# Fast-path layer-norm bias moved from VectorE to ScalarE, with a double-buffered FFN sum and reordered tile schedules

A Trainium2 kernel in raw Bass, reviewed for correctness before it was run.

## The reference

~~~python
import numpy as np
import jax
import jax.numpy as jnp
def _softmax(x, axis=-1):
    return jax.nn.softmax(x, axis=axis)
def _gelu(x):
    return jax.nn.gelu(x, approximate=True)
def _silu(x):
    return jax.nn.silu(x)
def _sigmoid(x):
    return jax.nn.sigmoid(x)
def _layernorm(x, axis=-1, eps=1e-05):
    m = jnp.mean(x, axis=axis, keepdims=True)
    v = jnp.var(x, axis=axis, keepdims=True)
    return (x - m) / jnp.sqrt(v + eps)
def _scatter_add(tgt, idx, src, axis=0):
    return tgt.at[idx].add(src)
def _segment_sum(src, seg, n):
    return jax.ops.segment_sum(src, seg, n)
kernel_name = 'mk_seq_postln_d1_jaxref_r4_f0de2a'
def setup_inputs(seed: int=0):
    np.random.seed(seed)
    _w = jnp.asarray
    def _L0_attn_setup():
        import jax, jax.numpy as jnp
        import numpy as np
        B, T, C = (4, 512, 256)
        H = 16
        D = C // H
        EPS = 1e-05
        def _rwkv_scan(r, k, v, w):
            b, t, c = r.shape
            wh = w.reshape(H, D)
            def split(u):
                return u.reshape(b, t, H, D).transpose(1, 0, 2, 3)
            rT, kT, vT = (split(r), split(k), split(v))
            def step(state, inp):
                kt, vt, rt = inp
                state = state * wh[None, :, :, None] + kt[..., :, None] * vt[..., None, :]
                out = jnp.einsum('bhij,bhj->bhi', state, rt)
                return (state, out)
            state0 = jnp.zeros((b, H, D, D), r.dtype)
            _, outs = jax.lax.scan(step, state0, (kT, vT, rT))
            return outs.transpose(1, 0, 2, 3).reshape(b, t, c)
        key = jax.random.key(seed)
        ks = jax.random.split(key, 14)
        std = 1.0 / np.sqrt(C)
        inp = {'x': jax.random.normal(ks[0], (B, T, C), jnp.float32), 'time_decay': jax.random.uniform(ks[1], (C,), jnp.float32, -0.1, -0.01), 'time_mix_k': jax.random.uniform(ks[2], (C,), jnp.float32, -0.1, 0.1), 'time_mix_v': jax.random.uniform(ks[3], (C,), jnp.float32, -0.1, 0.1), 'time_mix_r': jax.random.uniform(ks[4], (C,), jnp.float32, -0.1, 0.1), 'time_mix_g': jax.random.uniform(ks[5], (C,), jnp.float32, -0.1, 0.1), 'W_r': jax.random.normal(ks[6], (C, C), jnp.float32) * std, 'W_k': jax.random.normal(ks[7], (C, C), jnp.float32) * std, 'W_v': jax.random.normal(ks[8], (C, C), jnp.float32) * std, 'W_g': jax.random.normal(ks[9], (C, C), jnp.float32) * std, 'W_o': jax.random.normal(ks[10], (C, C), jnp.float32) * std, 'ln_gamma': jnp.ones((C,), jnp.float32), 'ln_beta': jnp.zeros((C,), jnp.float32)}
        return inp
    _L0_attn_in = _L0_attn_setup()
    def _L0_ffn_setup():
        import jax, jax.numpy as jnp
        import numpy as np
        BLOCK = 16
        _GRID = jnp.array([0.0, 0.5, 1.0, 1.5, 2.0, 3.0, 4.0, 6.0], dtype=jnp.float32)
        _MID = jnp.array([0.25, 0.75, 1.25, 1.75, 2.5, 3.5, 5.0], dtype=jnp.float32)
        def fp4_quant_dequant(x):
            shape = x.shape
            xb = x.reshape(shape[:-1] + (shape[-1] // BLOCK, BLOCK))
            scale = jnp.max(jnp.abs(xb), axis=-1, keepdims=True) / 6.0
            scale = jnp.maximum(scale, jnp.float32(1e-12))
            xn = xb / scale
            idx = jnp.searchsorted(_MID, jnp.abs(xn))
            q = _GRID[idx] * jnp.sign(xn) * scale
            return q.reshape(shape)
        def fp4_linear(x, w):
            xq = fp4_quant_dequant(x)
            wq = fp4_quant_dequant(w)
            return jnp.einsum('bsk,nk->bsn', xq, wq)
        key = jax.random.key(seed)
        k1, k2, k3, k4 = jax.random.split(key, 4)
        H, I = (256, 704)
        x = jax.random.normal(k1, (4, 1024, H), dtype=jnp.float32)
        w_gate = jax.random.normal(k2, (I, H), dtype=jnp.float32) * 0.02
        w_up = jax.random.normal(k3, (I, H), dtype=jnp.float32) * 0.02
        w_down = jax.random.normal(k4, (H, I), dtype=jnp.float32) * 0.02
        return {'x': x, 'w_gate': w_gate, 'w_up': w_up, 'w_down': w_down}
    _L0_ffn_in = _L0_ffn_setup()
    _d = {'L0_attn_x': _L0_attn_in['x'], 'L0_attn_time_decay': _L0_attn_in['time_decay'], 'L0_attn_time_mix_k': _L0_attn_in['time_mix_k'], 'L0_attn_time_mix_v': _L0_attn_in['time_mix_v'], 'L0_attn_time_mix_r': _L0_attn_in['time_mix_r'], 'L0_attn_time_mix_g': _L0_attn_in['time_mix_g'], 'L0_attn_W_r': _L0_attn_in['W_r'], 'L0_attn_W_k': _L0_attn_in['W_k'], 'L0_attn_W_v': _L0_attn_in['W_v'], 'L0_attn_W_g': _L0_attn_in['W_g'], 'L0_attn_W_o': _L0_attn_in['W_o'], 'L0_attn_ln_gamma': _L0_attn_in['ln_gamma'], 'L0_attn_ln_beta': _L0_attn_in['ln_beta'], 'L0_ffn_w_gate': _L0_ffn_in['w_gate'], 'L0_ffn_w_up': _L0_ffn_in['w_up'], 'L0_ffn_w_down': _L0_ffn_in['w_down']}
    _x0 = _d['L0_attn_x']
    _d['L0_attn_x'] = jax.random.normal(jax.random.fold_in(jax.random.key(seed), 1), (4, 1024, 256), dtype=_x0.dtype)
    del _x0
    return _d
def reference(L0_attn_x, L0_attn_time_decay, L0_attn_time_mix_k, L0_attn_time_mix_v, L0_attn_time_mix_r, L0_attn_time_mix_g, L0_attn_W_r, L0_attn_W_k, L0_attn_W_v, L0_attn_W_g, L0_attn_W_o, L0_attn_ln_gamma, L0_attn_ln_beta, L0_ffn_w_gate, L0_ffn_w_up, L0_ffn_w_down):
    def _L0_attn_ref(x, time_decay, time_mix_k, time_mix_v, time_mix_r, time_mix_g, W_r, W_k, W_v, W_g, W_o, ln_gamma, ln_beta):
        import jax, jax.numpy as jnp
        import numpy as np
        B, T, C = (4, 512, 256)
        H = 16
        D = C // H
        EPS = 1e-05
        def _rwkv_scan(r, k, v, w):
            b, t, c = r.shape
            wh = w.reshape(H, D)
            def split(u):
                return u.reshape(b, t, H, D).transpose(1, 0, 2, 3)
            rT, kT, vT = (split(r), split(k), split(v))
            def step(state, inp):
                kt, vt, rt = inp
                state = state * wh[None, :, :, None] + kt[..., :, None] * vt[..., None, :]
                out = jnp.einsum('bhij,bhj->bhi', state, rt)
                return (state, out)
            state0 = jnp.zeros((b, H, D, D), r.dtype)
            _, outs = jax.lax.scan(step, state0, (kT, vT, rT))
            return outs.transpose(1, 0, 2, 3).reshape(b, t, c)
        xx = jnp.concatenate([x[:, 1:2, :], x[:, :-1, :]], axis=1) - x
        xk = x + xx * time_mix_k
        xv = x + xx * time_mix_v
        xr = x + xx * time_mix_r
        xg = x + xx * time_mix_g
        r = xr @ W_r.T
        k = xk @ W_k.T
        v = xv @ W_v.T
        g = jax.nn.sigmoid(xg @ W_g.T)
        w = jnp.exp(-jnp.exp(time_decay))
        attn = _rwkv_scan(r, k, v, w)
        y = attn * g @ W_o.T
        mu = jnp.mean(y, axis=-1, keepdims=True)
        var = jnp.mean(jnp.square(y - mu), axis=-1, keepdims=True)
        return (y - mu) / jnp.sqrt(var + EPS) * ln_gamma + ln_beta
    def _L0_ffn_ref(x, w_gate, w_up, w_down):
        import jax, jax.numpy as jnp
        import numpy as np
        BLOCK = 16
        _GRID = jnp.array([0.0, 0.5, 1.0, 1.5, 2.0, 3.0, 4.0, 6.0], dtype=jnp.float32)
        _MID = jnp.array([0.25, 0.75, 1.25, 1.75, 2.5, 3.5, 5.0], dtype=jnp.float32)
        def fp4_quant_dequant(x):
            shape = x.shape
            xb = x.reshape(shape[:-1] + (shape[-1] // BLOCK, BLOCK))
            scale = jnp.max(jnp.abs(xb), axis=-1, keepdims=True) / 6.0
            scale = jnp.maximum(scale, jnp.float32(1e-12))
            xn = xb / scale
            idx = jnp.searchsorted(_MID, jnp.abs(xn))
            q = _GRID[idx] * jnp.sign(xn) * scale
            return q.reshape(shape)
        def fp4_linear(x, w):
            xq = fp4_quant_dequant(x)
            wq = fp4_quant_dequant(w)
            return jnp.einsum('bsk,nk->bsn', xq, wq)
        gate = fp4_linear(x, w_gate)
        y = fp4_linear(x, w_up)
        h = jax.nn.silu(gate) * y
        return fp4_linear(h, w_down)
    x = L0_attn_x
    x = _layernorm(x + _L0_attn_ref(x, L0_attn_time_decay, L0_attn_time_mix_k, L0_attn_time_mix_v, L0_attn_time_mix_r, L0_attn_time_mix_g, L0_attn_W_r, L0_attn_W_k, L0_attn_W_v, L0_attn_W_g, L0_attn_W_o, L0_attn_ln_gamma, L0_attn_ln_beta), axis=-1)
    x = _layernorm(x + _L0_ffn_ref(x, L0_ffn_w_gate, L0_ffn_w_up, L0_ffn_w_down), axis=-1)
    return x
_drawn_inputs = setup_inputs
def setup_inputs(seed=0):
    import zlib
    import numpy as np
    out = dict(_drawn_inputs(seed))
    spreads = {'L0_attn_ln_gamma': (1.0, 0.2), 'L0_attn_ln_beta': (0.0, 0.1)}
    factors = {'L0_attn_time_decay': 5.845}
    for name, (base, spread) in spreads.items():
        noise = np.random.default_rng([zlib.crc32(name.encode()), seed]).standard_normal(out[name].shape)
        drawn = base * np.exp(spread * noise) if base else spread * noise
        out[name] = jnp.asarray(drawn.astype(out[name].dtype))
    for name, factor in factors.items():
        out[name] = (out[name] * factor).astype(out[name].dtype)
    return out
~~~

## The kernel before

This version passed the check below.

Parts that the change does not touch are left out, as marked.

~~~python
from contextlib import ExitStack
import concourse.bass as bass
from concourse import mybir
F32 = mybir.dt.float32
F32R = mybir.dt.float32r
I32 = mybir.dt.int32
ALU = mybir.AluOpType
ACT = mybir.ActivationFunctionType
AX = mybir.AxisListType
P = 128
B, T, C = 4, 1024, 256
HEADS, D = 16, 16
HID = 704
BLK = 16
KC = C // P
TPB = T // P
MID = P // 2 - 1
NH = (HID + P - 1) // P
HPAD = NH * P
HH = HID // 2
QUADS = HEADS // 4
EPS = 1e-5
TWO_UP = 0x40800000
ROUND_UP = 0x0B400000
ROUND = 1.5 * 2.0 ** 22
BELOW = 1.0 - 2.0 ** -23
R, V, G, K = range(4)
XR = 8
SAFE_DECAY = 1.0
SCAN = 6
LAG_MAX = 7
DEEP = 4
NT = B * TPB
TAB, LN, LN2, QN = 12, 8, 4, 7
N1, N2, N3 = 5, 4, 5
COPY_ORDER = (0, 1, 3, 2)
class Tile:
    def __init__(self, b, c, back=0):
        self.b, self.c, self.back = b, c, back
    def count(self, per_tile, more):
        value = self.affine(per_tile * TPB, per_tile * self.c + more)
        return min(value, per_tile * B * TPB) if isinstance(value, int) else value
    def first(self):
        return isinstance(self.b, int) and self.b == 0 and self.c == 0
    def affine(self, per_batch, more):
        return self.b * per_batch + (more + per_batch * self.back)
def wait(eng, sem, value):
    if isinstance(value, int) and value <= 0:
        return
    eng.wait_ge(sem, value)
def tile_at(b, c):
    def tile(lag):
# ... lines 53 to 57 left out
def run_tiles(eng, step, early=None):
    for c in range(TPB):
        step(tile_at(0, c))
        if early and c == 0:
            early()
    with eng.Fori(1, B) as b:
# ... lines 64 to 67 left out
def live(n):
    return 0 <= n < NT
def need(eng, sem, tiles, per=1, more=0):
    wait(eng, sem, per * min(tiles, NT) + (more if tiles < NT else 0))
def either_path(eng, flag, run):
    too_fast = eng.value_load(flag[0:1, 0:1], min_val=0, max_val=1)
# ... lines 74 to 77 left out
def build(nc, x, time_decay, mix_k, mix_v, mix_r, mix_g, w_r, w_k, w_v, w_g, w_o, gamma, beta,
          w_gate, w_up, w_down, out):
    with ExitStack() as ctx:
        def sb(name, shape, dt=F32):
            return ctx.enter_context(nc.sbuf_tensor(name, shape, dt))[:]
        def sem(name):
            return ctx.enter_context(nc.semaphore(name))
        psum = ctx.enter_context(nc.psum_tensor("psum", [P, 8 * 512], F32))[:]
# ... lines 86 to 91 left out
        down_bank = (B_S0, B_UP, B_S1)
        s_bank = (B_PA, B_PB, B_S0, B_S1)
        ident = sb("ident", [P, P])
        block = sb("block", [P, P])
# ... lines 96 to 117 left out
        gamma_b = sb("gamma_b", [P, C])
        beta_b = sb("beta_b", [P, C])
        proj_t = sb("proj_t", [P, 5, KC, C])
        late = sb("late", [P, 4 * HID + HH])
        gu_in = late[:, 0:2 * NH * C].rearrange("p (i j c) -> p i j c", i=2, j=NH)
        hid, h_grid, h_mag = (late[:, i * HID:(i + 1) * HID] for i in range(3))
        sig_all = late[:, 3 * HID:4 * HID]
        sig_h = sig_all.rearrange("p (a n) -> p a n", a=2)
        late_down = sb("late_down", [P, KC * HID])
        down_in = late_down.rearrange("p (m n) -> p m n", m=KC)
        y_out = late_down[:, 2 * C:4 * C].rearrange("p (a n) -> p a n", a=2)
        u2 = late_down[:, 4 * C:5 * C]
        gu_hi = sb("gu_hi", [P, KC, 2 * HID], F32R)
        gu_lo = sb("gu_lo", [P, KC, 2 * HID], F32R)
        down_t = sb("down_t", [P, NH, C])
        q_inv = sb("q_inv", [P, 4, HPAD // BLK])
        q_scale = sb("q_scale", [P, 4, HPAD // BLK])
        x_tok = sb("x_tok", [P, XR, C])
        xb = sb("xb", [P, 2, C])
        x_t = sb("x_t", [P, 2, KC, P + 1])
        shift = sb("shift", [P, 2, KC, P])
        mix = sb("mix", [P, 2, 4, KC, P])
        rv = sb("rv", [P, 4, 2, KC, P])
        r_par = sb("r_par", [P, 2, KC, 2, P])
        v_tok = sb("v_tok", [P, 4, C])
# ... lines 143 to 153 left out
        u = sb("u", [P, C])
        x1 = sb("x1", [P, TPB, C])
        select = scores[:, 0, 7]
        scan_sum = scores[:, 0, 0:KC]
# ... lines 158 to 160 left out
        stats = sb("stats", [P, 3, 6])
        mv = sb("mv", [P, 3, 2])
        veps = sb("veps", [P, 3])
        rstd = sb("rstd", [P, 3])
        nmr = sb("nmr", [P, 3])
        x_grid = sb("x_grid", [P, C])
        x_mag = sb("x_mag", [P, C])
# ... lines 168 to 196 left out
        o_done, u_done, wo_done, xq_tr, gu_done = (sem("o_done"), sem("u_done"), sem("wo_done"),
                                                  sem("xq_tr"), sem("gu_done"))
        h_tr, down_done = sem("h_tr"), sem("down_done")
        x_moved, x_t_ready, rv_ready, v_tok_ready = (
            sem("x_moved"), sem("x_t_ready"), sem("rv_ready"), sem("v_tok_ready"))
        r_par_ready = sem("r_par_ready")
        tanh_ready, x1_ready, x_norm_ready = sem("tanh_ready"), sem("x1_ready"), sem("x_norm_ready")
        x_rstd, y_rstd = sem("x_rstd"), sem("y_rstd")
        x_mean, y_mean = sem("x_mean"), sem("y_mean")
        s_moved, sig_ready, xq_t_ready, h_t_ready = (sem("s_moved"), sem("sig_ready"),
# ... lines 207 to 209 left out
        xb_ready, state_ready, xq_ready, hq_ready = (sem("xb_ready"), sem("state_ready"),
                                                    sem("xq_ready"), sem("hq_ready"))
        shifted, mixed, kd_ready, attn_ready, s_half_ready = (
            sem("shifted"), sem("mixed"), sem("kd_ready"), sem("attn_ready"), sem("s_half_ready"))
        ln_step, xquant_step, hid_step, hquant_step, ln2_step = (
            sem("ln_step"), sem("xquant_step"), sem("hid_step"), sem("hquant_step"), sem("ln2_step"))
        y_ready, xq_copied = sem("y_ready"), sem("xq_copied")
        gu_hi_ready, gu_lo_ready, down_moved = (sem("gu_hi_ready"), sem("gu_lo_ready"),
                                               sem("down_moved"))
        norm1_step, norm2_step, norm3_step = (
            sem("norm1_step"), sem("norm2_step"), sem("norm3_step"))
        x1_done, xq_less = sem("x1_done"), sem("xq_less")
        x_in = [sem(f"x_in{i}") for i in range(XR)]
        y_stored = [sem(f"y_stored{i}") for i in range(2)]
        x_rows = x.rearrange("b (c p) f -> (b c) p f", p=P)
        out_rows = out.rearrange("b (c p) f -> (b c) p f", p=P)
        def heads(ap):
            return bass.AP(tensor=ap.tensor, offset=ap.offset,
                           ap=[list(ap.ap[0]), [4 * D, HEADS // 2], [3 * D, 2], [1, D]])
        def kd_pair(slot, pair):
            a = kd[:, slot, 64 * pair:64 * pair + 64]
            return bass.AP(tensor=a.tensor, offset=a.offset,
                           ap=[list(a.ap[0]), [3 * D, 2], [1, D]])
        def blocks(ap, n):
            return ap.rearrange("p (a k) -> p a k", a=n)
# ... lines 235 to 243 left out
        def _(sp):
            full = (NH - 1) * P
            half = HID - full
            sp.dma_start(td, time_decay.rearrange("(k p) -> p k", p=P),
                         allow_slow_non_contiguous=True).then_inc(td_in, 16)
            sp.dma_start(gu_in[:, 0, 0:NH - 1], w_gate[0:full, :].rearrange("(m p) c -> p m c", p=P)
                         ).then_inc(gate_loaded, 16)
# ... lines 251 to 256 left out
            for i, m in enumerate(vec):
                sp.dma_start(mu[:, i, :], m.rearrange("(k p) -> p k", p=P),
                             allow_slow_non_contiguous=True).then_inc(mu_in, 16)
            sp.dma_start(gu_in[:, 1, 0:NH - 1], w_up[0:full, :].rearrange("(m p) c -> p m c", p=P)
                         ).then_inc(up_loaded, 16)
# ... lines 262 to 264 left out
            for n in range(-2, NT + DEEP + 1):
# ... lines 266 to 270 left out
                if live(m):
                    sp.wait_ge(y_ready, m + 1)
                    sp.dma_start(out_rows[m], y_out[:, m % 2, :]).then_inc(y_stored[m % 2], 16)
            m = NT - 1
            for i in range(2):
                sp.wait_ge(y_stored[i], 16 * B * TPB // 2 + 1)
        @blk.gpsimd
        def _(pool):
# ... lines 279 to 296 left out
            def rstd_of(t, i):
                wait(pool, ln_step if i < 2 else ln2_step, t.count(LN if i < 2 else LN2,
                                                                  (3, 8, 4)[i]))
                if i:
                    wait(pool, x1_ready if i == 1 else y_ready, t.count(1, 0))
                g.tensor_tensor(rstd[:, i:i + 1], veps[:, i:i + 1], neg_half, ALU.pow
                                ).then_inc((rstd_ready, x_rstd, y_rstd)[i], 1)
                if i:
                    ready = x_norm_ready if i == 1 else rstd2_ready
                    wait(pool, (rstd_ready, x_rstd, y_rstd)[i], t.count(1, 1))
                    g.tensor_tensor(nmr[:, i:i + 1], mv[:, i, 0:1], rstd[:, i:i + 1], ALU.mult
                                    ).then_inc((rstd_ready, x_mean, y_mean)[i], 1)
                    wait(pool, (rstd_ready, x_mean, y_mean)[i], t.count(1, 1))
                    g.tensor_tensor(nmr[:, i:i + 1], nmr[:, i:i + 1], minus, ALU.mult
                                    ).then_inc(ready, 1)
            def dequantize(n):
                w = pieces[n]
                rows, cols = w.shape
                a = q_grid[0:rows, n % 2, 0:cols]
                pool.wait_ge(q_step[n % 2], QN * (n // 2 + 1))
                nb = cols // BLK
                g.tensor_tensor(blocks(w, nb), blocks(a, nb),
# ... lines 319 to 327 left out
            def step(tile):
# ... lines 329 to 345 left out
                if t is not None:
                    wait(pool, hquant_step, t.count(QN, QN))
                    wait(pool, h_tr, t.count(1, -1))
                    nb = HID // BLK
# ... lines 350 to 352 left out
                if t is not None:
                    rstd_of(t, 1)
                    wait(pool, xquant_step, t.count(QN, QN))
                    wait(pool, xq_tr, t.count(1, -1))
                    nb = C // BLK
# ... lines 358 to 365 left out
            def scale_hidden(m):
                pool.wait_ge(hquant_step, QN * (m + 1))
                wait(pool, h_tr, m - 1)
                nb = HID // BLK
                g.tensor_tensor(blocks(hq[:, m % 2, 0:HID], nb), blocks(h_grid, nb),
                                per_block(h_scale, nb), ALU.mult).then_inc(hq_ready, 1)
            def difference(n):
                pool.wait_ge(x_t_ready, n + 1)
                wait(pool, mixed, 4 * (n - 1))
                g.tensor_tensor(shift[:, n % 2], x_t[:, n % 2, :, 0:P],
                                x_t[:, n % 2, :, 1:P + 1], ALU.subtract).then_inc(shifted, 1)
            def add_beta(p):
                pool.wait_ge(x_in[p % TPB], 16 * (p // TPB + 1))
                wait(pool, norm1_step, N1 * (p - 1))
                g.tensor_tensor(xb[:, p % 2], x_tok[:, p % TPB], beta_b, ALU.add).then_inc(xb_ready, 1)
            def first_rstd(p):
                pool.wait_ge(norm1_step, N1 * p + 3)
                g.tensor_tensor(rstd[:, 0:1], veps[:, 0:1], neg_half, ALU.pow).then_inc(rstd_ready, 1)
            def second_rstd(p):
                pool.wait_ge(norm2_step, N2 * p + 3)
                g.tensor_tensor(rstd[:, 1:2], veps[:, 1:2], neg_half, ALU.pow).then_inc(x_rstd, 1)
            def third_rstd(m):
                pool.wait_ge(norm3_step, N3 * m + 4)
                g.tensor_tensor(rstd[:, 2:3], veps[:, 2:3], neg_half, ALU.pow).then_inc(y_rstd, 1)
            def mask(n, i):
                pool.wait_ge(s_moved, QUADS * n + i + 1)
                q = COPY_ORDER[i]
                a = scores[:, n % 2, 4 * q:4 * q + 4, :]
                g.affine_select(out=a, in_=a, compare_op=ALU.is_ge, fill=0.0, base=0,
                                pattern=[[0, 4], [1, P]], channel_multiplier=-1
                                ).then_inc(s_masked, 1)
            def tiles():
                difference(0)
                for n in range(NT + DEEP):
                    p = n - 1
                    if n == 0:
                        for i in range(4):
                            dequantize(i)
                    if live(p):
                        if p == 0:
                            pool.wait_ge(ln_in, 16 * 2)
                        add_beta(p)
                        first_rstd(p)
                        second_rstd(p)
                    if n == 1:
                        dequantize(4)
                    if n == 2:
                        dequantize(5)
                        dequantize(6)
                        pad_hidden()
                    if live(n - 3):
                        scale_hidden(n - 3)
                    if live(n):
                        for i in range(QUADS):
                            mask(n, i)
                    if live(n - DEEP):
                        third_rstd(n - DEEP)
                    if live(n + 1):
                        difference(n + 1)
                    if live(p):
                        scale_x(p)
            pool.wait_ge(zeroed, 2)
            pool.wait_ge(tab_step, TAB)
            def run(general):
                if general:
                    pool.wait_ge(ln_in, 16 * 2)
                    g.memset(half_pow, 0.5).then_inc(pow_reset, 1)
                    run_tiles(pool, step, early)
                else:
                    tiles()
            pool.wait_ge(flag_ready, 2)
            either_path(pool, flag, run)
        @blk.scalar
        def _(act):
# ... lines 440 to 444 left out
            act.wait_ge(edecay_done, 1)
            s.activation(decay, edecay, ACT.Exp, scale=-1.0).then_inc(decay_done, 1)
            act.wait_ge(exceeds_ready, 2)
            s.activation(tab_decay, edecay_min, ACT.Exp, scale=-1.0).then_inc(decay_done, 1)
            def move_x(t):
                wait(act, x_tr, t.count(1, 1))
# ... lines 451 to 488 left out
            def gate(t, i):
                wait(act, gu_done, t.count(2, i + 1))
                wait(act, hid_step, t.count(2, i - 1))
                s.activation(sig_h[:, i], B_GATE[:, 0:HH], ACT.Silu).then_inc(sig_ready, 1)
            def normalised(dst, src, i, sem):
                s.activation(dst, src, ACT.Identity, bias=nmr[:, i:i + 1], scale=rstd[:, i:i + 1]
                             ).then_inc(sem, 1)
            def step(tile):
# ... lines 497 to 506 left out
                if t is not None:
# ... lines 508 to 512 left out
                    s.activation(sig_g[:, t.c % 2], B_PB[:, 0:256].rearrange("p (k n) -> p k n", k=KC),
                                 ACT.Tanh, scale=0.5).then_inc(tanh_ready, 1)
                t = tile(7)
                if t is not None:
# ... lines 517 to 523 left out
                if t is not None:
                    wait(act, h_tr, t.count(1, 1))
                    wait(act, down_done, t.count(1, -1))
                    s.copy(hq_t[:, t.c % 2, 0:4], B_PA.rearrange("p (h n) -> p h n", h=4)
                           ).then_inc(h_t_ready, 1)
# ... lines 529 to 536 left out
                if t is not None:
                    wait(act, x_norm_ready, t.count(1, 1))
                    wait(act, ln_step, t.count(LN, LN))
                    wait(act, ln2_step, t.count(LN2, 1 - 4 * LN2))
                    wait(act, xquant_step, t.count(QN, 4 - 4 * QN))
                    normalised(x1[:, t.c], u, 1, x1_ready)
                t = tile(5)
# ... lines 544 to 562 left out
            def split_r(n):
                wait(act, s_done, QUADS * (n - 1))
                for par in range(2):
                    s.activation(r_par[:, n % 2, :, par], B_PA[:, 0:C].rearrange("p (k n) -> p k n", k=KC),
                                 ACT.Copy, scale=parity[:, par:par + 1]).then_inc(r_par_ready, 1)
            def tanh_g(n):
                act.wait_ge(g_k_done, n + 1)
                wait(act, gate_pow_ready, n - 1)
                s.activation(sig_g[:, n % 2], B_PB[:, 0:C].rearrange("p (k n) -> p k n", k=KC),
                             ACT.Tanh, scale=0.5).then_inc(tanh_ready, 1)
            def copy_v(n):
                act.wait_ge(v_tr, n + 1)
# ... lines 575 to 582 left out
            def silu(m):
                act.wait_ge(gu_done, m + 1)
                wait(act, hid_step, m)
                s.activation(sig_all, gate_out, ACT.Silu).then_inc(sig_ready, 1)
            def copy_hidden(m):
                act.wait_ge(h_tr, m + 1)
                wait(act, down_done, m - 1)
                s.copy(hq_t[:, m % 2, 0:4], B_PA.rearrange("p (h n) -> p h n", h=4)
                       ).then_inc(h_t_ready, 1)
                s.copy(hq_t[:, m % 2, 4:6], B_PB[:, 0:256].rearrange("p (h n) -> p h n", h=2)
                       ).then_inc(h_t_ready, 1)
            def low_x(m):
                act.wait_ge(xq_less, m + 1)
                wait(act, gu_done, m - 1)
                s.copy(xq_lo[:, m % 2], B_T[:, 0:C].rearrange("p (k n) -> p k n", k=KC)
                       ).then_inc(xq_t_ready, 1)
            def normalise_x(p):
                act.wait_ge(norm2_step, N2 * (p + 1))
                wait(act, norm3_step, N3 * (p - TPB) + 1)
                normalised(x1[:, p % TPB], u, 1, x1_done)
            def normalise_y(m):
                act.wait_ge(norm3_step, N3 * (m + 1))
                act.wait_ge(y_stored[m % 2], 16 * (m // 2) + 1)
                normalised(y_out[:, m % 2], u2, 2, y_ready)
            def tiles():
                for n in range(NT + DEEP):
                    if live(n - 3):
                        silu(n - 3)
                    if live(n):
                        copy_r_v(n)
                    if live(n - 2):
                        high_x(n - 2)
                    if live(n):
                        split_r(n)
                    if live(n - 2):
                        low_x(n - 2)
                    if live(n):
                        tanh_g(n)
                    if n == 0:
                        for i in range(4):
                            high_part(i)
                    if n == 3:
                        for i in range(3):
                            move_down(i)
                    if live(n):
                        copy_v(n)
                    if live(n - 1):
                        normalise_x(n - 1)
                    if live(n):
                        for i in range(QUADS):
                            copy_scores(n, i)
                    if n == 1:
                        for i in range(4, 8):
                            high_part(i)
                    if live(n + 1):
                        copy_x(n + 1)
                    if live(n - 3):
                        copy_hidden(n - 3)
                    if live(n - DEEP):
                        normalise_y(n - DEEP)
            def run(general):
                if general:
                    run_tiles(act, step, early)
                else:
                    tiles()
            act.wait_ge(flag_ready, 2)
            either_path(act, flag, run)
        @blk.tensor
        def _(pe):
            t_ = nc.tensor
            def transpose_x(t):
                wait(pe, x_in[t.c], t.affine(16, 16))
# ... lines 655 to 662 left out
            pe.wait_ge(exceeds_ready, 1)
            t_.matmul(B_PB[0:1, 0:KC], ones[:, 0:1], exceeds, start=True, stop=True
                      ).then_inc(exceeds_sum, 1)
            pe.wait_ge(tab_step, 8)
# ... lines 667 to 670 left out
            for k in range(KC):
                mm = t_.matmul(B_S0[:, k * P:(k + 1) * P], block, diag[:, k],
                               start=True, stop=True)
            mm.then_inc(block_mm, 1)
            transpose_x(Tile(0, 0))
# ... lines 676 to 769 left out
            def step(tile):
# ... lines 771 to 825 left out
                if t is not None:
                    for j in range(NH):
                        if j in (0, 4):
                            wait(pe, h_t_ready, t.count(2, 1 + j // 4))
                        mm = t_.matmul(B_PA[:, 0:C], hq_t[:, t.c % 2, j], down_t[:, j],
                                       start=(j == 0), stop=(j == NH - 1))
                    mm.then_inc(down_done, 1)
            def turn_x(n):
                pe.wait_ge(x_in[n % TPB], 16 * (n // TPB + 1))
                pe.wait_ge(v_tok_ready, n)
                turned(B_T, x_tok[:, n % TPB]).then_inc(x_tr, 1)
            def down(m):
                pe.wait_ge(h_t_ready, 2 * (m + 1))
                need(pe, s_moved, m + DEEP, QUADS)
                wait(pe, norm3_step, N3 * (m - 1) + 1)
                for j in range(NH):
                    mm = t_.matmul(B_S0[:, 0:C], hq_t[:, m % 2, j], down_t[:, j],
                                   start=(j == 0), stop=(j == NH - 1))
                mm.then_inc(down_done, 1)
            def sums(p):
                b, c = p // TPB, p % TPB
# ... lines 847 to 883 left out
            def scores_of(n):
# ... lines 885 to 887 left out
                pe.wait_ge(kd_ready, n + 1)
                wait(pe, norm3_step, N3 * (n - DEEP) + 1)
                wait(pe, sig_ready, n - 2)
                if n == 0:
# ... lines 892 to 915 left out
            def take_high(m):
                pe.wait_ge(xq_copied, m + 1)
                t_.matmul(B_T[:, 0:C], minus_ident, xq_hi[:, m % 2].rearrange("p k n -> p (k n)"),
                          start=False, stop=True, skip_group_check=True).then_inc(xq_less, 1)
            def tiles():
                for n in range(NT + DEEP):
# ... lines 922 to 932 left out
                    if live(p):
                        pe.wait_ge(attn_ready, p + 1)
                        wait(pe, hid_step, min(m2, NT))
                        if n == 2:
                            pe.wait_ge(gu_lo_ready, 8)
# ... lines 938 to 976 left out
                    if n == 1:
                        for i in range(4, 8):
                            if turn_bank[i % 4] is B_GATE:
                                pe.wait_ge(norm1_step, 4)
                            else:
                                pe.wait_ge(s_moved, QUADS * 2)
# ... lines 983 to 987 left out
                    if live(m3):
                        pe.wait_ge(hq_ready, m3 + 1)
                        need(pe, s_moved, n, QUADS, 2)
                        wait(pe, h_t_ready, 2 * m3)
                        hidden_turned(m3 % 2).then_inc(h_tr, 1)
                    if live(m2):
                        need(pe, s_moved, n, QUADS, 3)
# ... lines 995 to 1003 left out
        def _(dve):
            v = nc.vector
            def settle_dve(n):
                v.memset(idle[0:1, 4 + n:5 + n], 0.0)
            def chained(ins, sem, value):
                ins.then_inc(sem, 1)
                wait(dve, sem, value)
            def grid(k, src, dst, nb, scale, inv, mag, sem, at):
                rows = src.shape[0]
                s3, d3, m = blocks(src, nb), blocks(dst, nb), mag[0:rows, 0:nb * BLK]
# ... lines 1014 to 1041 left out
            first = block.rearrange("p (a b i) -> p b a i", b=2, i=D)[:, :, :, 0]
            v.tensor_reduce(parity, first, AX.X, ALU.add).then_inc(tab_step, 1)
            v.memset(zeros, 0.0).then_inc(tab_step, 1)
            dve.wait_ge(tab_step, 2)
# ... lines 1046 to 1099 left out
            def norm(k, src, n, sem, t, first):
# ... lines 1101 to 1104 left out
                elif k == 1:
                    settle_dve(n)
                    v.bn_aggr(mv[:, n], stats[:, n]).then_inc(sem, 1)
                else:
                    v.tensor_scalar(veps[:, n:n + 1], mv[:, n, 1:2], EPS, None, ALU.add
# ... lines 1110 to 1141 left out
            def step(tile):
# ... lines 1143 to 1188 left out
                def gated(i):
                    if t5 is None:
                        return
                    if i == 0:
                        wait(dve, hquant_step, t5.count(QN, 0))
                    wait(dve, sig_ready, t5.count(2, i + 1))
                    v.tensor_tensor(hid[:, i * HH:(i + 1) * HH], sig_h[:, i], B_UP[:, 0:HH], ALU.mult
# ... lines 1196 to 1205 left out
                if t7 is not None:
                    wait(dve, down_done, t7.count(1, 1))
                    wait(dve, y_ready, t7.count(1, 0))
                    v.tensor_tensor(u2, B_PA[:, 0:C], x1[:, t7.c], ALU.add).then_inc(ln2_step, 1)
                hgrid(2)
                norm3(0)
# ... lines 1212 to 1235 left out
                if t1 is not None:
# ... lines 1237 to 1241 left out
                    v.scalar_tensor_tensor(gate_pow[:, t1.c % 4], sig_g[:, t1.c % 2], 1.0, half_pow,
                                           ALU.add, ALU.mult).then_inc(gate_pow_ready, 1)
                hgrid(5)
                norm2(0)
# ... lines 1246 to 1255 left out
                gated(1)
            def mix_in(n, i):
                if i == 0:
                    dve.wait_ge(shifted, n + 1)
# ... lines 1260 to 1274 left out
            def gate_power(n):
                dve.wait_ge(tanh_ready, n + 1)
                v.scalar_tensor_tensor(gate_pow[:, n % 4], sig_g[:, n % 2], 1.0, half_pow,
                                       ALU.add, ALU.mult).then_inc(gate_pow_ready, 1)
            def gated_out(p):
                dve.wait_ge(o_done, p + 1)
# ... lines 1281 to 1284 left out
            def state_half(p):
# ... lines 1286 to 1288 left out
                v.tensor_tensor(s_half, part, half_decay, ALU.mult).then_inc(s_half_ready, 1)
            def state_next(p):
                dve.wait_ge(s_half_ready, (TPB - 1) * (p // TPB) + p % TPB + 1)
                v.tensor_tensor(state[:, (p + 1) % 2], s_half, half_decay, ALU.mult
                                ).then_inc(state_ready, 1)
            def statistics(src, i, sem):
                v.bn_stats(stats[:, i], src).then_inc(sem, 1)
            def moments(i, sem, value, alone):
                dve.wait_ge(sem, value)
                if alone:
                    settle_dve(i)
                v.bn_aggr(mv[:, i], stats[:, i]).then_inc(sem, 1)
            def steady(i, sem, value):
                dve.wait_ge(sem, value)
                v.tensor_scalar(veps[:, i:i + 1], mv[:, i, 1:2], EPS, None, ALU.add).then_inc(sem, 1)
            def minus_mean(i, rsem, rvalue, sem):
                dve.wait_ge(rsem, rvalue)
                v.scalar_tensor_tensor(nmr[:, i:i + 1], mv[:, i, 0:1], -1.0, rstd[:, i:i + 1],
                                       ALU.mult, ALU.mult).then_inc(sem, 1)
            def hstep(m, k):
                if not live(m):
                    return
                if k == 0:
                    dve.wait_ge(hid_step, m + 1)
                    wait(dve, hq_ready, m)
                grid(k, hid, h_grid, HID // BLK, h_scale, h_inv, h_mag, hquant_step,
                     lambda i: QN * m + i)
            def xstep(p, k):
                if not live(p):
                    return
                if k == 0:
                    dve.wait_ge(x1_done, p + 1)
                    wait(dve, xq_ready, p)
                grid(k, x1[:, p % TPB], x_grid, C // BLK, x_scale, x_inv, x_mag, xquant_step,
                     lambda i: QN * p + i)
            def between(n, i):
                if n == 1:
                    quantize(4, i)
                if n == 2:
                    quantize(5, i)
                    quantize(6, i)
            def tiles():
                for n in range(NT + DEEP):
                    p, m3, m4 = n - 1, n - 3, n - DEEP
                    drain = not live(n)
                    if n == 0:
                        weights(0, 1)
                    if n == 2:
                        for i in range(4, 8):
                            low_part(i)
                    if live(m3):
                        dve.wait_ge(sig_ready, m3 + 1)
                        v.tensor_tensor(hid, sig_all, up_out, ALU.mult).then_inc(hid_step, 1)
                    hstep(m3, 0)
                    if live(n):
                        mix_in(n, R)
                    hstep(m3, 1)
                    if live(n):
                        mix_in(n, V)
                    hstep(m3, 2)
                    hstep(m3, 3)
                    if live(p):
                        gated_out(p)
                        if p % TPB != TPB - 1:
                            state_half(p)
                    if live(m4):
                        dve.wait_ge(down_done, m4 + 1)
                        wait(dve, y_ready, m4)
                        v.tensor_tensor(u2, B_S0[:, 0:C], x1[:, m4 % TPB], ALU.add
                                        ).then_inc(norm3_step, 1)
                    hstep(m3, 4)
                    if live(n):
                        mix_in(n, G)
                    between(n, 0)
                    between(n, 1)
                    if live(p):
                        dve.wait_ge(wo_done, p + 1)
                        statistics(B_GATE[:, 0:C], 0, norm1_step)
                    if live(n):
                        mix_in(n, K)
                    if live(p):
                        moments(0, norm1_step, N1 * p + 1, drain)
                        steady(0, norm1_step, N1 * p + 2)
                    if n == 0:
                        weights(2)
                    hstep(m3, 5)
                    if live(p):
                        if p == 0:
                            dve.wait_ge(ln_in, 16 * 2)
                        v.scalar_tensor_tensor(u1, B_GATE[:, 0:C], mv[:, 0, 0:1], gamma_b,
                                               ALU.subtract, ALU.mult).then_inc(norm1_step, 1)
                        between(n, 2)
                        dve.wait_ge(norm1_step, N1 * p + 4)
                        dve.wait_ge(rstd_ready, p + 1)
                        dve.wait_ge(xb_ready, p + 1)
                        wait(dve, x1_done, p)
                        v.scalar_tensor_tensor(u, u1, rstd[:, 0:1], xb[:, p % 2], ALU.mult, ALU.add
                                               ).then_inc(norm1_step, 1)
                        between(n, 3)
                        dve.wait_ge(norm1_step, N1 * p + 5)
                        statistics(u, 1, norm2_step)
                    if live(n):
                        keys(n)
                    if live(p):
                        moments(1, norm2_step, N2 * p + 1, drain)
                        steady(1, norm2_step, N2 * p + 2)
                    hstep(m3, 6)
                    between(n, 4)
                    if live(m4):
                        dve.wait_ge(norm3_step, N3 * m4 + 1)
                        statistics(u2, 2, norm3_step)
                    if live(n):
                        gate_power(n)
                    if live(p):
                        minus_mean(1, x_rstd, p + 1, norm2_step)
                    if live(m4):
                        moments(2, norm3_step, N3 * m4 + 2, drain)
                    if live(p) and p % TPB != TPB - 1:
                        state_next(p)
                    if live(m4):
                        steady(2, norm3_step, N3 * m4 + 3)
                    between(n, 5)
                    between(n, 6)
                    for k in range(4):
                        xstep(p, k)
                    if live(m4):
                        minus_mean(2, y_rstd, m4 + 1, norm3_step)
                    for k in range(4, QN):
                        xstep(p, k)
                    if n == 0:
                        for i in range(4):
                            low_part(i)
                        weights(3)
            dve.wait_ge(mu_in, 16 * 4)
            dve.wait_ge(zeroed, 2)
            dve.wait_ge(tabs_moved, 5)
            def run(general):
                if general:
                    dve.wait_ge(ln_in, 16 * 2)
                    dve.wait_ge(w_tr, 5)
                    v.tensor_reduce(select_row, ident.rearrange("p (h j) -> p j h", j=D), AX.X,
                                    ALU.add).then_inc(select_step, 1)
                    dve.wait_ge(select_step, 1)
                    v.memset(scan_sum, 0.0).then_inc(scan_step, 1)
                    run_tiles(dve, step, early)
                else:
                    tiles()
            dve.wait_ge(flag_ready, 2)
            either_path(dve, flag, run)
_INS = ["L0_attn_x", "L0_attn_time_decay", "L0_attn_time_mix_k", "L0_attn_time_mix_v",
        "L0_attn_time_mix_r", "L0_attn_time_mix_g", "L0_attn_W_r", "L0_attn_W_k", "L0_attn_W_v",
        "L0_attn_W_g", "L0_attn_W_o", "L0_attn_ln_gamma", "L0_attn_ln_beta", "L0_ffn_w_gate",
        "L0_ffn_w_up", "L0_ffn_w_down"]
_OUTS = [((B, T, C), "float32")]
def kernel(**inputs):
# ... lines 1444 to 1449 left out
    for name in _INS:
        a = _np.ascontiguousarray(inputs[name])
        arrays[f"in_{name}_dram"] = a
        args.append(nc.dram_tensor(f"in_{name}_dram", a.shape, _mybir.dt.from_np(a.dtype), kind="ExternalInput").ap())
    for i, (shape, dtype) in enumerate(_OUTS):
        dt = _mybir.dt.from_np(_np.dtype(dtype))
        args.append(nc.dram_tensor(f"out_{i}_dram", shape, dt, kind="ExternalOutput").ap())
# ... lines 1457 to 1461 left out
~~~

## The change

The change takes the two `minus_mean` instructions off VectorE in the fast path and has ScalarE compute `-mean * rstd` with two small Copy activations, counted by the new semaphores `x_shift` and `y_shift`. The FFN residual sum moves from `u2` into a two-slot `y_sum`, so the final normalisation can run one trip later and VectorE need not wait for it. VectorE, GpSimd and ScalarE steps are reordered to shorten the waits inside a trip, and `N2` and `N3` shrink to match the removed increments.

~~~diff
--- before.py
+++ after.py
@@ -31,9 +31,9 @@
 LAG_MAX = 7
 DEEP = 4
 NT = B * TPB
 TAB, LN, LN2, QN = 12, 8, 4, 7
-N1, N2, N3 = 5, 4, 5
+N1, N2, N3 = 5, 3, 4
 COPY_ORDER = (0, 1, 3, 2)
 class Tile:
     def __init__(self, b, c, back=0):
         self.b, self.c, self.back = b, c, back
@@ -126,8 +126,9 @@
         late_down = sb("late_down", [P, KC * HID])
         down_in = late_down.rearrange("p (m n) -> p m n", m=KC)
         y_out = late_down[:, 2 * C:4 * C].rearrange("p (a n) -> p a n", a=2)
         u2 = late_down[:, 4 * C:5 * C]
+        y_sum = sb("y_sum", [P, 2, C])
         gu_hi = sb("gu_hi", [P, KC, 2 * HID], F32R)
         gu_lo = sb("gu_lo", [P, KC, 2 * HID], F32R)
         down_t = sb("down_t", [P, NH, C])
         q_inv = sb("q_inv", [P, 4, HPAD // BLK])
@@ -218,8 +219,9 @@
                                                sem("down_moved"))
         norm1_step, norm2_step, norm3_step = (
             sem("norm1_step"), sem("norm2_step"), sem("norm3_step"))
         x1_done, xq_less = sem("x1_done"), sem("xq_less")
+        x_shift, y_shift = sem("x_shift"), sem("y_shift")
         x_in = [sem(f"x_in{i}") for i in range(XR)]
         y_stored = [sem(f"y_stored{i}") for i in range(2)]
         x_rows = x.rearrange("b (c p) f -> (b c) p f", p=P)
         out_rows = out.rearrange("b (c p) f -> (b c) p f", p=P)
@@ -398,9 +400,9 @@
                 difference(0)
                 for n in range(NT + DEEP):
                     p = n - 1
                     if n == 0:
-                        for i in range(4):
+                        for i in range(3):
                             dequantize(i)
                     if live(p):
                         if p == 0:
                             pool.wait_ge(ln_in, 16 * 2)
@@ -414,15 +416,17 @@
                         dequantize(6)
                         pad_hidden()
                     if live(n - 3):
                         scale_hidden(n - 3)
+                    if live(n - DEEP):
+                        third_rstd(n - DEEP)
                     if live(n):
                         for i in range(QUADS):
                             mask(n, i)
-                    if live(n - DEEP):
-                        third_rstd(n - DEEP)
                     if live(n + 1):
                         difference(n + 1)
+                    if n == 0:
+                        dequantize(3)
                     if live(p):
                         scale_x(p)
             pool.wait_ge(zeroed, 2)
             pool.wait_ge(tab_step, TAB)
@@ -595,18 +599,27 @@
                 act.wait_ge(xq_less, m + 1)
                 wait(act, gu_done, m - 1)
                 s.copy(xq_lo[:, m % 2], B_T[:, 0:C].rearrange("p (k n) -> p k n", k=KC)
                        ).then_inc(xq_t_ready, 1)
+            def bias(i, moments, value, rsem, rvalue, shift):
+                act.wait_ge(moments, value)
+                s.activation(nmr[:, i:i + 1], mv[:, i, 0:1], ACT.Copy, scale=-1.0).then_inc(shift, 1)
+                act.wait_ge(rsem, rvalue)
+                act.wait_ge(shift, 2 * rvalue - 1)
+                s.activation(nmr[:, i:i + 1], nmr[:, i:i + 1], ACT.Copy, scale=rstd[:, i:i + 1]
+                             ).then_inc(shift, 1)
             def normalise_x(p):
-                act.wait_ge(norm2_step, N2 * (p + 1))
+                bias(1, norm2_step, N2 * p + 2, x_rstd, p + 1, x_shift)
+                act.wait_ge(x_shift, 2 * (p + 1))
                 wait(act, norm3_step, N3 * (p - TPB) + 1)
                 normalised(x1[:, p % TPB], u, 1, x1_done)
             def normalise_y(m):
-                act.wait_ge(norm3_step, N3 * (m + 1))
+                bias(2, norm3_step, N3 * m + 3, y_rstd, m + 1, y_shift)
+                act.wait_ge(y_shift, 2 * (m + 1))
                 act.wait_ge(y_stored[m % 2], 16 * (m // 2) + 1)
-                normalised(y_out[:, m % 2], u2, 2, y_ready)
+                normalised(y_out[:, m % 2], y_sum[:, m % 2], 2, y_ready)
             def tiles():
-                for n in range(NT + DEEP):
+                for n in range(NT + DEEP + 1):
                     if live(n - 3):
                         silu(n - 3)
                     if live(n):
                         copy_r_v(n)
@@ -617,8 +630,10 @@
                     if live(n - 2):
                         low_x(n - 2)
                     if live(n):
                         tanh_g(n)
+                    if live(n - DEEP - 1):
+                        normalise_y(n - DEEP - 1)
                     if n == 0:
                         for i in range(4):
                             high_part(i)
                     if n == 3:
@@ -633,14 +648,12 @@
                             copy_scores(n, i)
                     if n == 1:
                         for i in range(4, 8):
                             high_part(i)
+                    if live(n - 3):
+                        copy_hidden(n - 3)
                     if live(n + 1):
                         copy_x(n + 1)
-                    if live(n - 3):
-                        copy_hidden(n - 3)
-                    if live(n - DEEP):
-                        normalise_y(n - DEEP)
             def run(general):
                 if general:
                     run_tiles(act, step, early)
                 else:
@@ -1300,12 +1313,8 @@
                 v.bn_aggr(mv[:, i], stats[:, i]).then_inc(sem, 1)
             def steady(i, sem, value):
                 dve.wait_ge(sem, value)
                 v.tensor_scalar(veps[:, i:i + 1], mv[:, i, 1:2], EPS, None, ALU.add).then_inc(sem, 1)
-            def minus_mean(i, rsem, rvalue, sem):
-                dve.wait_ge(rsem, rvalue)
-                v.scalar_tensor_tensor(nmr[:, i:i + 1], mv[:, i, 0:1], -1.0, rstd[:, i:i + 1],
-                                       ALU.mult, ALU.mult).then_inc(sem, 1)
             def hstep(m, k):
                 if not live(m):
                     return
                 if k == 0:
@@ -1332,52 +1341,52 @@
                     p, m3, m4 = n - 1, n - 3, n - DEEP
                     drain = not live(n)
                     if n == 0:
                         weights(0, 1)
+                        dve.wait_ge(mu_in, 16 * 4)
                     if n == 2:
                         for i in range(4, 8):
                             low_part(i)
+                    if live(n):
+                        mix_in(n, R)
+                        mix_in(n, V)
                     if live(m3):
                         dve.wait_ge(sig_ready, m3 + 1)
                         v.tensor_tensor(hid, sig_all, up_out, ALU.mult).then_inc(hid_step, 1)
                     hstep(m3, 0)
                     if live(n):
-                        mix_in(n, R)
+                        mix_in(n, G)
                     hstep(m3, 1)
-                    if live(n):
-                        mix_in(n, V)
                     hstep(m3, 2)
+                    if live(m4):
+                        dve.wait_ge(down_done, m4 + 1)
+                        wait(dve, y_ready, m4 - 1)
+                        v.tensor_tensor(y_sum[:, m4 % 2], B_S0[:, 0:C], x1[:, m4 % TPB], ALU.add
+                                        ).then_inc(norm3_step, 1)
                     hstep(m3, 3)
                     if live(p):
                         gated_out(p)
                         if p % TPB != TPB - 1:
                             state_half(p)
-                    if live(m4):
-                        dve.wait_ge(down_done, m4 + 1)
-                        wait(dve, y_ready, m4)
-                        v.tensor_tensor(u2, B_S0[:, 0:C], x1[:, m4 % TPB], ALU.add
-                                        ).then_inc(norm3_step, 1)
+                    if live(n):
+                        mix_in(n, K)
                     hstep(m3, 4)
-                    if live(n):
-                        mix_in(n, G)
                     between(n, 0)
                     between(n, 1)
                     if live(p):
                         dve.wait_ge(wo_done, p + 1)
                         statistics(B_GATE[:, 0:C], 0, norm1_step)
-                    if live(n):
-                        mix_in(n, K)
-                    if live(p):
-                        moments(0, norm1_step, N1 * p + 1, drain)
+                        moments(0, norm1_step, N1 * p + 1, True)
                         steady(0, norm1_step, N1 * p + 2)
                     if n == 0:
                         weights(2)
-                    hstep(m3, 5)
                     if live(p):
                         if p == 0:
                             dve.wait_ge(ln_in, 16 * 2)
                         v.scalar_tensor_tensor(u1, B_GATE[:, 0:C], mv[:, 0, 0:1], gamma_b,
                                                ALU.subtract, ALU.mult).then_inc(norm1_step, 1)
+                    hstep(m3, 5)
+                    if live(p):
                         between(n, 2)
                         dve.wait_ge(norm1_step, N1 * p + 4)
                         dve.wait_ge(rstd_ready, p + 1)
                         dve.wait_ge(xb_ready, p + 1)
@@ -1386,46 +1395,39 @@
                                                ).then_inc(norm1_step, 1)
                         between(n, 3)
                         dve.wait_ge(norm1_step, N1 * p + 5)
                         statistics(u, 1, norm2_step)
+                        moments(1, norm2_step, N2 * p + 1, True)
+                        steady(1, norm2_step, N2 * p + 2)
                     if live(n):
                         keys(n)
-                    if live(p):
-                        moments(1, norm2_step, N2 * p + 1, drain)
-                        steady(1, norm2_step, N2 * p + 2)
                     hstep(m3, 6)
                     between(n, 4)
                     if live(m4):
                         dve.wait_ge(norm3_step, N3 * m4 + 1)
-                        statistics(u2, 2, norm3_step)
-                    if live(n):
-                        gate_power(n)
-                    if live(p):
-                        minus_mean(1, x_rstd, p + 1, norm2_step)
-                    if live(m4):
-                        moments(2, norm3_step, N3 * m4 + 2, drain)
+                        statistics(y_sum[:, m4 % 2], 2, norm3_step)
+                        moments(2, norm3_step, N3 * m4 + 2, True)
+                        if m4:
+                            dve.wait_ge(y_shift, 2 * m4)
+                        steady(2, norm3_step, N3 * m4 + 3)
                     if live(p) and p % TPB != TPB - 1:
                         state_next(p)
-                    if live(m4):
-                        steady(2, norm3_step, N3 * m4 + 3)
+                    if live(n):
+                        gate_power(n)
                     between(n, 5)
                     between(n, 6)
-                    for k in range(4):
-                        xstep(p, k)
-                    if live(m4):
-                        minus_mean(2, y_rstd, m4 + 1, norm3_step)
-                    for k in range(4, QN):
+                    for k in range(QN):
                         xstep(p, k)
                     if n == 0:
                         for i in range(4):
                             low_part(i)
                         weights(3)
-            dve.wait_ge(mu_in, 16 * 4)
             dve.wait_ge(zeroed, 2)
             dve.wait_ge(tabs_moved, 5)
             def run(general):
                 if general:
                     dve.wait_ge(ln_in, 16 * 2)
+                    dve.wait_ge(mu_in, 16 * 4)
                     dve.wait_ge(w_tr, 5)
                     v.tensor_reduce(select_row, ident.rearrange("p (h j) -> p j h", j=D), AX.X,
                                     ALU.add).then_inc(select_step, 1)
                     dve.wait_ge(select_step, 1)
~~~

## The check

The check is the build for the chip, then a run in the instruction-level simulator with its race detector on. The run must end, and the outputs must be finite and agree with the reference within bounds. The ways it can end:

A. it passes
B. a data race: two accesses to the same memory (SBUF, PSUM or DRAM) that nothing orders, a PSUM bank conflict among them
C. a semaphore race: a wait that different increments can meet, or an increment or clear that is not ordered with a wait and can change what the wait sees
D. deadlock or hang: instructions wait on each other for ever, whether the build finds the cycle, the simulator stops, or the run times out
E. NaN or inf turns up in an output or on the way
F. wrong values: finite, but they differ from the reference by more than the check allows
G. a read of memory that was never written or still holds another tile's data, or an access out of bounds
H. the build refuses the kernel: no space, an operand or instruction that the hardware rules do not allow, or a check of the builder such as low-precision accumulation
I. the chip stops the program with an error

## The review, before the run

**Step counts.** `norm2_step` now gets statistics, moments and steady, which is 3 = `N2`. `norm3_step` gets the add, statistics, moments and steady, which is 4 = `N3`.
- `second_rstd` waits for `N2*p+3` and `third_rstd` for `N3*m+4`, both the steady step.
- `bias` waits for `N2*p+2` and `N3*m+3`, both the moments step.
- PE's waits for `N3*(...)+1` still mean that the add has read `B_S0`.
- `x_shift` and `y_shift` have ScalarE as sole incrementer, two per tile. ScalarE runs to `NT + DEEP + 1`, so `normalise_y(31)` is issued.

**x side (index 1).** `u` for tile p+1 waits for `x1_done >= p+1`, so `normalise_x(p)` has finished. The next writes of `mv[:, 1]`, `veps[:, 1]` and `rstd[:, 1]` all follow it. Safe.

**y side (index 2).** The old add waited for `y_ready >= m4`, which also protected `mv`, `veps` and `rstd` of column 2. The new wait is `wait(dve, y_ready, m4 - 1)`. That is right for the two `y_sum` slots, but it only proves `normalise_y(m4-2)` finished. The single-slot columns now rest on `dve.wait_ge(y_shift, 2 * m4)`.

- `veps[:, 2]`: that wait precedes `steady(2, ...)` and implies `third_rstd(m4-1)` is done. Safe.
- `mv[:, 2]`: `moments(2, norm3_step, N3 * m4 + 2, True)` stands before the `y_shift` wait. Its `bn_aggr` overwrites the mean that the first activation of `bias(2, ...)` for m4-1 reads on ScalarE.
- `rstd[:, 2]`: `y_shift = 2*m4` means the second Copy is done. The `normalised(y_out...)` after it still reads `rstd[:, 2:3]` as its scale. `third_rstd(m4)` may overwrite that column once steady has run. It now stands before `mask(n, i)`, whose `s_moved` wait would have proved the read finished.

**Looking for an indirect order, n=5, m4=1.** ScalarE runs `tanh_g(5)`, then `normalise_y(0)`, then `copy_v(5)`. VectorE runs `moments(2)` for tile 1 in the same trip.
- Its earlier visible waits include `sig_ready` 3 (silu, before `normalise_y`), `down_done` 2 (needing `copy_hidden(1)` and the scores of trip 4), `x1_done` 4 (trip 4), `rstd_ready` and `wo_done`.
- `keys(5)` is partly hidden. It needs the K projection and perhaps `tanh_ready`, and both precede `normalise_y(0)`.
- No PE event up to `g_k_done(5)` can know of `normalise_y(0)`, since `tanh_g(5)` waits for it first.
- The `y_ready` wait is for 0, so it is skipped.

Nothing visible orders the ScalarE read of `mv[:, 2, 0:1]` before the `bn_aggr` write. Simulated time probably separates them, since `keys`, `hstep(m3, 6)` and `bn_stats` lie between, but that is not an ordering. The Trainium overview page says engines run in parallel and meet only through semaphores.

**Deadlock.**
- The add now waits for `down_done` before `gated_out(p)`. It needs `down(m4)` ahead of the output projection on PE. The old position, before the `wo_done` wait, suggests this, but the PE order is partly hidden.
- `dequantize(3)` now follows `mask(0, *)`. The old VectorE order already ran `low_part(0..3)` before `weights(3)`, so those parts cannot need piece 3.
- `third_rstd` before `mask` needs only VectorE's steady and ScalarE's `y_shift`, neither of which depends on `mask(n)`.
- `copy_hidden` before `copy_x` closes no visible cycle.

**Rest.**
- `y_out` is still guarded by `y_stored`, and `x1` by `N3*(p-TPB)+1`.
- bn_stats to bn_aggr keeps its semaphore wait and the settle instruction.
- Copy with a per-partition scale is already used by `split_r`. The numerics are the same product.
- `mu_in` is awaited on both paths before `mu` is read.
- `y_sum` adds 2 KiB per partition, and about 110 KiB of known tensors leaves room.

Least trusted place: the `moments(2, ...)` call ahead of the `y_shift` wait, then `rstd[:, 2]` against `normalised`.

A 0.20, B 0.67, C 0.02, D 0.06, E 0.01, F 0.02, G 0.01, H 0.01, I 0.00

Forecast: B

## The result

The version failed with a data race.

~~~text
RaceCondition: Single-core race (core 0)
WRITE(mv) without proper synchronization with prior op READ(mv) which is Activation instruction #119, but this WRITE is only synchronized with Activation instructions through #118.
Prior Instruction I-1915 : ACT Activation wait:S[norm3_step]>=3 out=[dt.float32@nmr_set+2:[[3, 128], [1, 1]]] in=[dt.float32@mv_set+4:[[6, 128], [1, 1]], 0, -1, 0] func=ActivationFunctionType.Copy  update:S[y_shift]++1
Current Instruction I-11488 : DVE BNStatsAggregate out=[dt.float32@mv_set+4:[[6, 128], [1, 2]]] in=[dt.float32@stats_set+12:[[18, 128], [1, 6]]]  update:S[norm3_step]++1
~~~

## The repair

A later version passed the same check. Against the failing version:

~~~diff
--- before.py
+++ after.py
@@ -1399,21 +1399,20 @@
                         moments(1, norm2_step, N2 * p + 1, True)
                         steady(1, norm2_step, N2 * p + 2)
                     if live(n):
                         keys(n)
                     hstep(m3, 6)
                     between(n, 4)
                     if live(m4):
                         dve.wait_ge(norm3_step, N3 * m4 + 1)
                         statistics(y_sum[:, m4 % 2], 2, norm3_step)
+                        wait(dve, y_ready, m4)
                         moments(2, norm3_step, N3 * m4 + 2, True)
-                        if m4:
-                            dve.wait_ge(y_shift, 2 * m4)
                         steady(2, norm3_step, N3 * m4 + 3)
                     if live(p) and p % TPB != TPB - 1:
                         state_next(p)
                     if live(n):
                         gate_power(n)
                     between(n, 5)
                     between(n, 6)
                     for k in range(QN):
                         xstep(p, k)
~~~

## Why

**The fault.** The change moved the bias computation to ScalarE. The new `bias` contains

`s.activation(nmr[:, i:i + 1], mv[:, i, 0:1], ACT.Copy, scale=-1.0).then_inc(shift, 1)`

so ScalarE now reads `mv`, which VectorE writes. Before the change, `minus_mean` did that read on VectorE itself, and the add of each tile waited for `y_ready >= m4`. The change weakened that wait to `wait(dve, y_ready, m4 - 1)`, which fits the two slots of `y_sum`. Column 2 of `mv`, `veps` and `rstd` still has one slot.

The change put a guard for the single slots here:

`moments(2, norm3_step, N3 * m4 + 2, True)`
`if m4:`
`dve.wait_ge(y_shift, 2 * m4)`

The guard stands after the `bn_aggr` inside `moments`. It protects `veps`, which `steady` writes next, but not `mv`, which has already been overwritten.

**The message.** The prior instruction waits for `norm3_step>=3`. `bias` for index 2 waits for `N3 * m + 3` with `N3` = 4, so 3 means m = 0. It reads `mv_set+4`; rows of `mv` hold 3 × 2 values, so offset 4 is the mean of column 2. The `BNStatsAggregate` writes two values from the same offset.

ScalarE issues `normalise_y(0)` at n = 5, because the call is `normalise_y(n - DEEP - 1)` and `DEEP` is 4. VectorE reaches the next write of the column, `moments(2)` for m4 = 1, at n = 5 as well. There the add's wait has value 0 and is skipped, and the `y_shift` wait comes later.

The checker finds VectorE ordered after ScalarE's work up to #118, while the read is #119. In code order, the activation directly before the bias at n = 5 is the one in `tanh_g(5)`. That agrees with #118 if the numbers count ScalarE's instructions consecutively, which the message does not say.

**The repair.** It puts `wait(dve, y_ready, m4)` before `moments(2, ...)` and drops the `y_shift` wait. `y_ready` is incremented by `normalised` at the end of `normalise_y`.

That instruction follows a wait for `y_shift >= 2 * (m + 1)`, and the second Copy follows a wait for the first. So `y_ready >= m4` means that tile m4-1 has finished reading `mv`, `rstd` and `nmr`. This is a real ordering and cures the race; it does not merely quiet the checker. The old wait is implied by the new one, so its removal costs nothing. The helper `wait` skips the value 0, so `if m4` is not needed.

Choosing `y_ready` also covers `rstd[:, 2:3]`. `third_rstd(m4)` waits only for the `steady` step of the same tile, and `y_shift >= 2 * m4` did not prove that the final `normalised` of tile m4-1 had read its scale. Moving the `y_shift` wait above `moments` would therefore order the `mv` pair and leave `rstd` without a visible order (not run).

The repair leaves the double-buffered `y_sum`, the other reorderings and the x side alone. On the x side, `wait(dve, x1_done, p)` before the write of `u` already precedes `moments(1, ...)`.

**Not settled.** The run reports one pair, so it does not show whether the `rstd` pair would have been reported next. It does not show whether any value was wrong in the simulator. The lines left out hide how VectorE came to be ordered up to #118.

## On a chip

It could do harm: if VectorE's `bn_aggr` for one tile lands before ScalarE's Copy has read the mean, the previous tile is normalised with the next tile's mean, with no error raised by the program. This rests on the code and on the Trainium overview page, which says that engines run in parallel and that unsynchronised access to the same memory is a real hazard. Whether the timing on a chip would ever let the write win is not shown.

## The review in hindsight

The forecast was right, and the review named the exact pair that the checker reported. The deciding step was to ask what the old `y_ready` wait had guarded besides the sum buffer: "The single-slot columns now rest on `dve.wait_ge(y_shift, 2 * m4)`." It then compared the place of that wait with each write of the column and found that "`moments(2, norm3_step, N3 * m4 + 2, True)` stands before the `y_shift` wait."

Working out n = 5, m4 = 1 was also right. It saw that the `y_ready` wait has value 0 there, and that events up to `tanh_g(5)` cannot cover `normalise_y(0)`. That agrees with the message, which reports an order one instruction short of the read.

The second suspicion, `rstd[:, 2]` against `normalised`, was not reported by the run, but the repair's choice of `y_ready` closes it too.

## What to carry to other kernels

When one buffer is doubled and its wait is relaxed by a trip, list every other buffer that the old wait also protected; each one that still has a single slot needs an ordering that still covers it; one wait may cover several. Place that wait before the first write of the next round, not between two of the writes. When an instruction moves to another engine, its reads of what the old engine writes become cross-engine reads, so look for the next writer of each operand and the semaphore that holds it back. Prefer the completion of the last reader in the chain to that of an intermediate step, and check that every earlier read is ordered before it.
